# A change to a kernel

A Trainium2 kernel in Tile. Each change is traced through the code before it is run; then its result is given, and at the end why.

## The inputs

From the reference program:

~~~python
kernel_name = 'mk_gps_d1_gnn_r8_0d03de'
~~~

The reference program's inputs, by name, type and shape:

~~~text
x: float32 [6250, 256]
src: int32 [100000]
dst: int32 [100000]
L0_gnn_W1: float32 [256, 256]
L0_gnn_b1: float32 [256]
L0_gnn_W2: float32 [256, 256]
L0_gnn_b2: float32 [256]
L0_mix_kln_weight: float32 [8, 1, 32]
L0_mix_kln_bias: float32 [8, 1, 32]
L0_mix_vln_weight: float32 [8, 1, 32]
L0_mix_vln_bias: float32 [8, 1, 32]
L0_ffn_gate_w: float32 [256, 8]
L0_ffn_gate_b: float32 [8]
L0_ffn_w1: float32 [8, 256, 1024]
L0_ffn_b1: float32 [8, 1024]
L0_ffn_w2: float32 [8, 1024, 256]
L0_ffn_b2: float32 [8, 256]
~~~

## The kernel

This version passes the check below. Parts that the changes do not touch are left out, as marked.

~~~python
from contextlib import ExitStack
import concourse.bass as bass
import concourse.tile as tile
from concourse import mybir
from concourse._compat import with_exitstack
F32 = mybir.dt.float32
BF16 = mybir.dt.bfloat16
I32 = mybir.dt.int32
AF = mybir.ActivationFunctionType
OP = mybir.AluOpType
AX = mybir.AxisListType
ET = mybir.EngineType
P = 128
N = 6250
D = 256
NT = 49
LAST = N - (NT - 1) * P
G = 7
NG = NT // G
DZ = 3 * D
DW = DZ + 2
E_N = 100000
KTOP = 1 << 30
SR, SG = 98, 8
SW = SG * P
REM = E_N - (SR - 1) * SW
PSRC = 54 * P
PAD = 224.0
NB = NT
J0 = 22
JP = J0 // 2
NC = JP + 1
GT = 10
GE = GT * P
NW = NB * NC
SRT = (SR + 2) * SW
NSC = (E_N + P - 1) // P
AW = D + 1
RW = 2 * D + 2
NOV = (NT + 1) * P
H, HC = 8, 32
NE, F = 8, 1024
FC = F // P
CAP = 977
SLOTS = NE * CAP
CT = (CAP + P - 1) // P
CLAST = CAP - (CT - 1) * P
EPS = 1e-5
NZ = 19
NM = 8
NR = 2
FMAX = 3.4028234663852886e38
def rows(t):
    return P if t < NT - 1 else LAST
@with_exitstack
def gnn_mix_moe_kernel(ctx: ExitStack, tc: tile.TileContext, x, src, dst, w1t, b1g, w2t, b2g,
                       kw, kb, vw, vb, gate_w, gate_b, fw1, fb1, fw2, fb2, out):
    nc = tc.nc
    dram = ctx.enter_context(tc.tile_pool(name="dram", bufs=1, space=bass.MemoryType.DRAM))
    z_d = dram.tile([NT * P, DZ], BF16, name="z_d")
    srt_d = dram.tile([SRT], I32, name="srt_d")
    st_d = dram.tile([64 * NC, 1], I32, name="st_d")
    ovf_d = dram.tile([NOV, AW], F32, name="ovf_d")
    buf_d = dram.tile([SLOTS + NT * P, RW], F32, name="buf_d")
    const = ctx.enter_context(tc.tile_pool(name="const", bufs=1))
    jp = const.tile([P, P], I32, name="jp")
    nc.gpsimd.iota(jp, pattern=[[1, P]], base=0, channel_multiplier=-1)
    ident = const.tile([P, P], F32, name="ident")
    nc.vector.tensor_scalar(ident, jp, 0.0, None, op0=OP.is_equal)
    before = const.tile([P, P], BF16, name="before")
    nc.vector.tensor_scalar(before, jp, 0.0, None, op0=OP.is_gt)
    minus = const.tile([P, P], BF16, name="minus")
    nc.vector.tensor_scalar(minus, ident, -1.0, None, op0=OP.mult)
    ones_b = const.tile([P, P], BF16, name="ones_b")
    nc.vector.memset(ones_b, 1.0)
    ones_f = const.tile([P, P], F32, name="ones_f")
    nc.vector.memset(ones_f, 1.0)
    iot = const.tile([P, 2 * P], I32, name="iot")
    nc.gpsimd.iota(iot, pattern=[[1, 2 * P]], base=0, channel_multiplier=0)
    lane = const.tile([P, P], F32, name="lane")
    nc.vector.tensor_copy(lane, iot[:, :P])
    rev = const.tile([P, NE], F32, name="rev")
    nc.vector.tensor_scalar(rev, iot[:, :NE], -1.0, float(NE), op0=OP.mult, op1=OP.add)
    tok_i = const.tile([P, NT], I32, name="tok_i")
    nc.gpsimd.iota(tok_i, pattern=[[P, NT]], base=SLOTS, channel_multiplier=1)
    tok = const.tile([P, NT], F32, name="tok")
    nc.vector.tensor_copy(tok, tok_i)
    num = const.tile([P, NT], F32, name="num")
    nc.vector.tensor_scalar(num, tok, -float(SLOTS), None, op0=OP.add)
    eps = const.tile([P, 1], F32, name="eps")
    nc.vector.memset(eps, EPS)
    mv1 = const.tile([P, NT, 2], F32, name="mv1")
    rs1 = const.tile([P, NT], F32, name="rs1")
    nm1 = const.tile([P, NT], F32, name="nm1")
    st_r = const.tile([1, NW], I32, name="st_r")
    nscan = const.tile([1, 1], I32, name="nscan")
    gw = const.tile([P, 2, NE], F32, name="gw")
    gb = const.tile([P, NE], F32, name="gb")
    fb1_s = const.tile([P, NE * FC], F32, name="fb1_s")
    wc = const.tile([P, 2, D], F32, name="wc")
    bias = const.tile([P, D], F32, name="bias")
    kwc = const.tile([P, 2], F32, name="kwc")
    kbc = const.tile([P, 2], F32, name="kbc")
    vwr = const.tile([P, D], F32, name="vwr")
    vbr = const.tile([P, D], F32, name="vbr")
    wgt_p = ctx.enter_context(tc.tile_pool(name="wgt", bufs=2))
    zs_ = ExitStack()
    z_p = zs_.enter_context(tc.tile_pool(name="z", bufs=1))
    z_s = z_p.tile([P, J0, DW], BF16, name="z_s")
    def load_x(t, t0, n):
        full = n if t0 + n < NT else n - 1
        if full < n:
            nc.vector.memset(t[:, n - 1, :], 0.0)
        if full:
            nc.sync.dma_start(t[:, :full, :],
                              x[t0 * P:(t0 + full) * P, :].rearrange("(t p) d -> p t d", p=P))
        if full < n:
            nc.sync.dma_start(t[:LAST, n - 1, :], x[(NT - 1) * P:, :])
    with tc.tile_pool(name="early", bufs=1) as ep, tc.tile_pool(name="work", bufs=2) as wp, \
            tc.tile_pool(name="eps", bufs=1, space=bass.MemoryType.PSUM) as pp:
        s_i = ep.tile([SR, SW], I32, name="s_i")
        d_i = ep.tile([SR, SW], I32, name="d_i")
        for t, a, v, eng in ((s_i, src, PSRC, nc.sync), (d_i, dst, 0, nc.scalar)):
            nc.vector.memset(t[96:SR, REM:], v)
            eng.dma_start(t[:96, :], a[:96 * SW].rearrange("(r w) -> r w", w=SW))
            eng.dma_start(t[96:97, :], a[None, 96 * SW:97 * SW])
            eng.dma_start(t[97:98, :REM], a[None, 97 * SW:])
        w2s = ep.tile([P, 2, D], F32, name="w2s")
# ... lines 129 to 131 left out
        bias2 = ep.tile([P, D], F32, name="bias2")
# ... lines 133 to 141 left out
        zero = ep.tile([P, RW], F32, name="zero")
        nc.gpsimd.memset(zero, 0.0)
        nc.gpsimd.memset(zero[:, RW - 1:], float(NT * P))
        nz = SLOTS // P
        nc.scalar.dma_start(buf_d[:nz * P, :].rearrange("(t p) d -> p t d", p=P),
                            zero[:, None, :].to_broadcast([P, nz, RW]))
        nc.scalar.dma_start(buf_d[nz * P:SLOTS, :], zero[:SLOTS - nz * P, :])
        nc.scalar.dma_start(ovf_d.rearrange("(t p) d -> p t d", p=P),
                            zero[:, None, :AW].to_broadcast([P, NT + 1, AW]))
        padk = ep.tile([2, SW], F32, name="padk")
        nc.gpsimd.memset(padk, PAD)
        nc.scalar.dma_start(srt_d[SR * SW:].rearrange("(r w) -> r w", w=SW), padk.bitcast(I32))
        nc.gpsimd.memset(z_s[:, :, DZ:], 1.0)
        kx = ep.tile([SR, SW], F32, name="kx")
        ky = ep.tile([SR, SW], F32, name="ky")
        kxi, kyi = kx.bitcast(I32), ky.bitcast(I32)
        nc.vector.tensor_scalar(kyi, s_i, 7, 20, op0=OP.logical_shift_right, op1=OP.logical_shift_left)
        nc.vector.tensor_scalar(kxi, d_i, 7, KTOP, op0=OP.logical_shift_left, op1=OP.bitwise_or)
        nc.vector.tensor_tensor(kxi, kxi, kyi, op=OP.bitwise_or)
# ... lines 161 to 163 left out
        HS = SW // 2
        halves = (slice(0, HS), slice(HS, SW))
        def pairs(a, b, j, mirror=False):
            a = a.rearrange("r (m q) -> r m q", q=2 * j)
            b = b.rearrange("r (m q) -> r m q", q=2 * j)
            lo, hi = a[:, :, :j], a[:, :, j:]
            if mirror:
                hi = hi[:, :, ::-1]
            nc.vector.tensor_tensor(b[:, :, :j], lo, hi, op=OP.min)
            nc.vector.tensor_tensor(b[:, :, j:], lo, hi, op=OP.max)
        def step(j, mirror=False):
            nonlocal cur, oth
            pairs(cur, oth, j, mirror)
            cur, oth = oth, cur
        def last_steps():
            nonlocal cur, oth
            for hf in halves:
                a, b = cur, oth
                for j in (4, 2, 1):
                    pairs(a[:, hf], b[:, hf], j)
                    a, b = b, a
            cur, oth = oth, cur
        for k in range(10):
            step(1 << k, True)
            for i in reversed(range(3 if k == 9 else 0, k)):
                step(1 << i)
        last_steps()
        for q in range(1, 8):
            B = 1 << q
            h = B // 2
            pn = pp.tile([P, SG, P], F32, name="pn")
            pr = pp.tile([P, SG, P], F32, name="pr")
            for k, hf in enumerate(halves):
                nc.scalar.copy(oth[:, hf], cur[:, hf][:, ::-1])
                for g in range(4 * k, 4 * k + 4):
                    nc.tensor.transpose(pn[:, g, :SR], cur[:, g * P:(g + 1) * P], ident[:SR, :SR])
                for g in range(4 * k, 4 * k + 4):
                    nc.tensor.transpose(pr[:, (g + 4) % 8, :SR], oth[:, g * P:(g + 1) * P], ident[:SR, :SR])
            c, o = (ep.tile([P, SG, SR], F32, name=f"c{i}") for i in range(2))
            low = wp.tile([P, SG, 64], F32, name="low", bufs=1)
# ... lines 204 to 206 left out
            if nb:
# ... lines 208 to 211 left out
                for b in (slice(0, SG // 2), slice(SG // 2, SG)):
                    nc.scalar.copy(l[:, b], v[:, b, :, :h])
                    nc.vector.tensor_tensor(t[:, b, :, :h], l[:, b], w[:, b, :, h:][:, :, :, ::-1], op=OP.min)
                    nc.vector.tensor_tensor(t[:, b, :, h:], l[:, b, :, ::-1], w[:, b, :, h:], op=OP.max)
            n = max(0, rem - h)
            if n:
                i0 = s + B - rem
                l = low[:, :, nb * h:nb * h + n]
                nc.scalar.copy(l, pn[:, :, i0:i0 + n])
                nc.vector.tensor_tensor(c[:, :, i0:i0 + n], l, pr[:, :, s + h:SR][:, :, ::-1], op=OP.min)
                nc.vector.tensor_tensor(c[:, :, s + h:], l[:, :, ::-1], pr[:, :, s + h:SR], op=OP.max)
                if i0 > s:
                    nc.scalar.copy(c[:, :, s:i0], pn[:, :, s:i0])
            elif rem:
                nc.scalar.copy(c[:, :, s:], pn[:, :, s:SR])
            j = h // 2
            while j:
# ... lines 229 to 231 left out
                nc.vector.tensor_tensor(w[:, :, :, :j], v[:, :, :, :j], v[:, :, :, j:], op=OP.min)
                nc.vector.tensor_tensor(w[:, :, :, j:], v[:, :, :, :j], v[:, :, :, j:], op=OP.max)
                n = max(0, SR - s - j)
                if n:
                    nc.vector.tensor_tensor(o[:, :, s:s + n], c[:, :, s:s + n], c[:, :, s + j:], op=OP.min)
                    nc.vector.tensor_tensor(o[:, :, s + j:], c[:, :, s:s + n], c[:, :, s + j:], op=OP.max)
                e = min(s + j, SR)
                if e > s + n:
                    nc.scalar.copy(o[:, :, s + n:e], c[:, :, s + n:e])
                c, o = o, c
                j //= 2
# ... lines 243 to 245 left out
            pt = pp.tile([P, SG, P], F32, name="pn")
            lo = wp.tile([SR, SG, P // 2], F32, name="lo", bufs=1)
            u = cur.rearrange("r (g p) -> r g p", p=P)
            for k in range(2):
# ... lines 250 to 253 left out
                for g in range(4 * k, 4 * k + 4):
                    nc.tensor.transpose(pt[:SR, g, :], o[:, g, :], ident)
                nc.scalar.copy(lo[:, gs], pt[:SR, gs, :P // 2])
            for k in range(2):
                gs = slice(4 * k, 4 * k + 4)
                nc.vector.tensor_tensor(u[:, gs, :P // 2], lo[:, gs], pt[:SR, gs, P // 2:], op=OP.min)
                nc.vector.tensor_tensor(u[:, gs, P // 2:], lo[:, gs], pt[:SR, gs, P // 2:], op=OP.max)
            for i in (5, 4, 3):
                step(1 << i)
            last_steps()
        for r0, r1 in ((0, 96), (96, SR)):
            nc.sync.dma_start(srt_d[r0 * SW:r1 * SW].rearrange("(r w) -> r w", w=SW), cur.bitcast(I32)[r0:r1])
        nc.vector.tensor_add(bias, bias, bias2)
        HQ = 256
        dig = [ep.tile([SR, SW], BF16, name=f"dig{i}") for i in range(2)]
# ... lines 269 to 272 left out
        ph = pp.tile([P, 2 * NB], F32, name="ph")
        HC2 = slice(0, 2 * NC)
        for i in range(SW // (2 * HQ)):
            cs = slice(i * 2 * HQ, (i + 1) * 2 * HQ)
            hot = []
            for k, n in ((0, NB), (1, NC)):
                o1 = ep.tile([SR, 2, n, HQ], BF16, name=f"o1{k}")
                v = dig[k][:, cs].rearrange("r (h i) -> r h i", i=HQ)
                for u in range(n):
                    nc.vector.tensor_scalar(o1[:, :, u, :], v, float(u), None, op0=OP.is_equal)
                hot.append(o1.rearrange("r h u i -> r (h u) i"))
            for m in range(HQ):
                nc.tensor.matmul(ph[HC2], hot[1][:, :, m], hot[0][:, :, m], start=(i == 0 and m == 0),
                                 stop=(i == SW // (2 * HQ) - 1 and m == HQ - 1))
        pi = ep.tile([P, 1], I32, name="pi")
        nc.gpsimd.iota(pi, pattern=[[0, 1]], base=0, channel_multiplier=1)
        hf = ep.tile([P, 2], F32, name="hf")
        nc.vector.tensor_scalar(hf[:, 1:], pi, float(NC), None, op0=OP.is_ge)
        nc.vector.tensor_scalar(hf[:, :1], pi, float(NC), None, op0=OP.is_lt)
        pc_ = ep.tile([P, 1], F32, name="pc_")
        nc.vector.tensor_scalar(pc_, hf[:, 1:], -float(NC), None, op0=OP.mult)
        nc.vector.tensor_tensor(pc_, pc_, pi, op=OP.add)
        cnt = ep.tile([P, NB], F32, name="cnt")
        nc.vector.tensor_scalar(cnt[HC2], ph[HC2, :NB], hf[HC2, :1], None, op0=OP.mult)
        nc.vector.scalar_tensor_tensor(cnt[HC2], ph[HC2, NB:], hf[HC2, 1:], cnt[HC2], op0=OP.mult, op1=OP.add)
        cb = [ep.tile([P, NB + 1], F32, name=f"cb{i}") for i in range(2)]
# ... lines 299 to 307 left out
        less = ep.tile([P, NC], F32, name="less")
        nc.vector.tensor_scalar(less, lane[:, :NC], pc_, None, op0=OP.is_gt)
        same = ep.tile([P, NC], F32, name="same")
        nc.vector.tensor_scalar(same, lane[:, :NC], pc_, None, op0=OP.is_equal)
        pst = pp.tile([P, NB], F32, name="ph")
        nc.tensor.matmul(pst[:NC], ones_f[HC2, :NC], cb[0][HC2, :NB], start=True, stop=False)
        nc.tensor.matmul(pst[:NC], less[HC2], cnt[HC2], start=False, stop=True)
        st_i = ep.tile([NC, NB], I32, name="st_i")
        nc.vector.tensor_copy(st_i, pst[:NC])
        with nc.allow_non_contiguous_dma("a few hundred numbers"):
            nc.sync.dma_start(st_d[:NW].rearrange("(b c) o -> c (b o)", c=NC), st_i)
        nc.sync.dma_start(st_d[NW:].rearrange("n o -> o n"), padk.bitcast(I32)[:1, :(64 - NB) * NC])
        pcn = pp.tile([P, NB], F32, name="ph")
        nc.tensor.matmul(pcn[:NC], same[HC2], cnt[HC2], start=True, stop=True)
        room = ep.tile([P, 1], F32, name="room")
        nc.vector.tensor_scalar(room, pi, float(NC - 1), float(GE - P), op0=OP.is_equal, op1=OP.mult)
        nc.vector.tensor_scalar(room, room, float(P), None, op0=OP.add)
        ovr = ep.tile([P, NB], F32, name="ovr")
        nc.vector.tensor_scalar(ovr[:NC], pcn[:NC], room[:NC], None, op0=OP.is_gt)
        ovm = ep.tile([P, 1], F32, name="ovm")
        nc.vector.tensor_reduce(ovm[:NC], ovr[:NC], AX.X, OP.max)
        pov = pp.tile([P, 1], F32, name="ph")
        nc.tensor.matmul(pov[:1], ovm[:NC], ones_f[:NC, :1], start=True, stop=True)
        nc.vector.tensor_scalar(nscan, pov[:1], 0.0, float(NSC), op0=OP.is_gt, op1=OP.mult)
        nc.sync.dma_start(st_r, st_d[:NW].rearrange("n o -> o n"))
        for g in range(NG):
            gs = slice(g * G, (g + 1) * G)
            xg = wp.tile([P, G, D], F32, name="xg")
            load_x(xg, g * G, G)
            st6 = wp.tile([P, G, 6], F32, name="st6")
# ... lines 338 to 340 left out
            nc.scalar.activation(rs1[:, gs], mv1[:, gs, 1], AF.Sqrt, bias=eps)
            nc.vector.reciprocal(rs1[:, gs], rs1[:, gs])
            nc.vector.scalar_tensor_tensor(nm1[:, gs], mv1[:, gs, 0], -1.0, rs1[:, gs], op0=OP.mult,
                                           op1=OP.mult)
            for t in range(G):
                tt = g * G + t
                zr = z_s[:, tt, :] if tt < J0 else wp.tile([P, DW], BF16, name="zr", bufs=3)
                xn = wp.tile([P, D], F32, name="xn")
                nc.scalar.activation(xn, xg[:, t, :], AF.Identity, scale=rs1[:, tt:tt + 1],
                                     bias=nm1[:, tt:tt + 1])
                pT = pp.tile([P, 2, P], F32, name="pT")
                for c in range(2):
                    nc.tensor.transpose(pT[:, c, :], xn[:, c * P:(c + 1) * P], ident)
                xT = wp.tile([P, 2, P], F32, name="xT")
                nc.scalar.copy(xT, pT)
                pz = pp.tile([P, D], F32, name="pz", bufs=2)
                for c in range(2):
                    nc.tensor.matmul(pz, xT[:, c, :], w2s[:, c, :], start=(c == 0), stop=(c == 1))
                for k in range(3):
                    nc.scalar.copy(zr[:, k * D:(k + 1) * D], pz)
                    if k < 2:
                        nc.tensor.matmul(pz, minus, zr[:, k * D:(k + 1) * D], start=False, stop=True,
                                         skip_group_check=True)
                nc.sync.dma_start(z_d[tt * P:(tt + 1) * P, :], zr[:, :DZ])
    def add_rows(ps, lhsT, z, first, last):
        nc.tensor.matmul(ps[:, :AW], lhsT, z[:, 2 * D:DZ + 1], start=first, stop=False, skip_group_check=True)
        nc.tensor.matmul(ps[:, :D], lhsT, z[:, D:2 * D], start=False, stop=False, skip_group_check=True)
        nc.tensor.matmul(ps[:, :D], lhsT, z[:, :D], start=False, stop=last, skip_group_check=True)
    nit = nc.values_load(nscan[0:1, 0:1], min_val=0, max_val=NSC,
                         skip_runtime_bounds_check_because="zero or NSC by its arithmetic")
    with tc.tile_pool(name="over", bufs=1) as op, \
            tc.tile_pool(name="ops", bufs=1, space=bass.MemoryType.PSUM) as pp:
        own = op.tile([P, 1], I32, name="own")
        nc.gpsimd.iota(own, pattern=[[0, 1]], base=NT * P, channel_multiplier=1)
        ownf = op.tile([P, 1], F32, name="ownf")
        nc.vector.tensor_copy(ownf, own)
        rank = op.tile([P, 1], F32, name="rank")
        nc.vector.tensor_scalar(rank, ownf, -float(NT * P), None, op0=OP.add)
        with tc.For_i(0, nit) as i:
            key = op.tile([P, 1], I32, name="key")
            nc.sync.dma_start(key, srt_d[bass.ds(i * P, P)].rearrange("(p o) -> p o", o=1))
            ngb = op.tile([P, 1], I32, name="ngb")
            nc.vector.tensor_scalar(ngb, key, 7, (1 << 13) - 1, op0=OP.logical_shift_right, op1=OP.bitwise_and)
            bk = op.tile([P, 1], I32, name="bk")
            nc.vector.tensor_scalar(bk, key, 20, 63, op0=OP.logical_shift_right, op1=OP.bitwise_and)
            sr = op.tile([P, 1], I32, name="sr")
            nc.vector.tensor_scalar(sr, key, P - 1, None, op0=OP.bitwise_and)
            nc.vector.scalar_tensor_tensor(sr, bk, float(P), sr, op0=OP.mult, op1=OP.add)
            cl = op.tile([P, 1], I32, name="cl")
            nc.vector.tensor_scalar(cl, ngb, 8, None, op0=OP.logical_shift_right)
            cf = op.tile([P, 1], F32, name="cf")
            nc.vector.tensor_scalar(cf, cl, float(NC - 1), None, op0=OP.min)
            room = op.tile([P, 1], F32, name="room")
# ... lines 394 to 396 left out
            first = op.tile([P, 1], I32, name="first")
            nc.gpsimd.indirect_dma_start(out=first, out_offset=None, in_=st_d,
                                         in_offset=bass.IndirectOffsetOnAxis(ap=cl, axis=0))
            nc.vector.tensor_tensor(room, room, first, op=OP.add)
            on = op.tile([P, 1], F32, name="on")
            nc.vector.tensor_tensor(on, room, rank, op=OP.is_le)
            real = op.tile([P, 1], F32, name="real")
            nc.vector.tensor_scalar(real, sr, float(NT * P), None, op0=OP.is_lt)
            nc.vector.tensor_mul(on, on, real)
            tf = op.tile([P, 1], F32, name="tf")
# ... lines 407 to 409 left out
            ti = op.tile([P, 1], I32, name="ti")
            nc.vector.tensor_copy(ti, tf)
            wide = op.tile([P, P], F32, name="wide")
            nc.vector.tensor_scalar(wide, ones_f, tf, None, op0=OP.mult)
            pw = pp.tile([P, P], F32, name="pw")
            nc.tensor.transpose(pw, wide, ident)
            eqo = op.tile([P, P], BF16, name="eqo")
            nc.vector.tensor_scalar(eqo, pw, tf, None, op0=OP.is_equal)
            zo = op.tile([P, DW], BF16, name="zo")
            nc.vector.memset(zo[:, DZ:], 1.0)
            nc.gpsimd.indirect_dma_start(out=zo[:, :DZ], out_offset=None, in_=z_d,
                                         in_offset=bass.IndirectOffsetOnAxis(ap=ngb, axis=0))
            po = pp.tile([P, AW], F32, name="po")
            add_rows(po, eqo, zo, True, True)
            so = op.tile([P, AW], F32, name="so")
            nc.gpsimd.indirect_dma_start(out=so, out_offset=None, in_=ovf_d,
                                         in_offset=bass.IndirectOffsetOnAxis(ap=ti, axis=0))
            nc.vector.tensor_add(so, so, po)
            nc.gpsimd.indirect_dma_start(out=ovf_d, out_offset=bass.IndirectOffsetOnAxis(ap=ti, axis=0),
                                         in_=so, in_offset=None)
            nc.vector.tensor_scalar(rank, rank, float(P), None, op0=OP.add)
    def expert_weights(e):
        w1e = wgt_p.tile([P, 2, F], F32, name="w1e")
        nc.scalar.dma_start(w1e, fw1[e].rearrange("(c p) f -> p c f", p=P))
        w2e = wgt_p.tile([P, FC, D], F32, name="w2e")
        nc.scalar.dma_start(w2e, fw2[e].rearrange("(c p) d -> p c d", p=P))
        b2e = wgt_p.tile([P, D], F32, name="b2e")
        nc.scalar.dma_start(b2e, fb2[e:e + 1, :].to_broadcast([P, D]))
        return w1e, w2e, b2e
    with tc.tile_pool(name="gather", bufs=1) as ap_, tc.tile_pool(name="gwork", bufs=2) as wp, \
            tc.tile_pool(name="gps", bufs=1, space=bass.MemoryType.PSUM) as pp:
        lane_p = pp.tile([P, 2 * P], F32, name="lane_p")
        nc.vector.tensor_copy(lane_p, iot)
        base = ap_.tile([P, NW], I32, name="base")
        nc.gpsimd.iota(base, pattern=[[32, NB], [1, NC]], base=0, channel_multiplier=0)
        nc.vector.tensor_scalar(base, base, 15, KTOP, op0=OP.logical_shift_left, op1=OP.bitwise_or)
        def edges(b0, nb):
            kg = ap_.tile([P, G, GT], I32, name="kg", bufs=2)
            kc = ap_.tile([G * NC, P], I32, name="kc", bufs=2)
            for b in range(nb):
# ... lines 450 to 452 left out
                for c in range(NC):
                    nc.sync.dma_start(kc[b * NC + c:b * NC + c + 1, :], srt_d[None, bass.ds(offs[c], P)])
                nc.sync.dma_start(kg[:, b, :],
                                  srt_d[bass.ds(offs[JP], GE)].rearrange("(p t) -> p t", t=GT))
            pk = pp.tile([P, G * NC], F32, name="pc", bufs=2)
            n = nb * NC
            nc.tensor.transpose(pk[:, :n], kc.bitcast(F32)[:n], ident[:n, :n])
            ci = ap_.tile([P, G * NC], I32, name="ci", bufs=2)
            nvl = ap_.tile([P, G * NC], F32, name="nvl", bufs=2)
            sll = ap_.tile([P, G * NC], F32, name="sll", bufs=2)
# ... lines 463 to 468 left out
            idx = ap_.tile([P, G, GT], I32, name="idx", bufs=2)
            nc.vector.tensor_scalar(idx[:, :nb], kg[:, :nb], 7, (1 << 13) - 1, op0=OP.logical_shift_right,
                                    op1=OP.bitwise_and)
            sn = ap_.tile([P, G, GT], I32, name="sn", bufs=2)
# ... lines 473 to 476 left out
            lf = ap_.tile([P, G, GT], F32, name="lf", bufs=2)
            for b in range(nb):
                nc.vector.tensor_scalar(lf[:, b, :], sn[:, b, :], -float((b0 + b) * P + (KTOP >> 13)), None,
                                        op0=OP.add)
            return [(idx[:, b, :], lf[:, b, :, None], nvl[:, b * NC:b * NC + JP, None],
                     sll[:, b * NC:b * NC + JP, None]) for b in range(nb)]
        batches = [(0, 1), (1, 2), (3, 4)] + [(g * G, G) for g in range(1, NG)]
        at_hand = []
        def bucket_edges(b):
            if not at_hand:
                at_hand.extend(edges(*batches.pop(0)))
            mine = at_hand.pop(0)
            if not at_hand and batches:
                at_hand.extend(edges(*batches.pop(0)))
            return mine
        zb = []
        for i in range(NZ):
            zt = ap_.tile([P, DW], BF16, name=f"zb{i}")
            nc.gpsimd.memset(zt[:, DZ:], 1.0)
            zb.append(zt)
        def bucket(b):
            ov = wp.tile([P, AW], F32, name="ov")
            nc.sync.dma_start(ov, ovf_d[b * P:(b + 1) * P, :])
            idx, lf, nvl, sll = bucket_edges(b)
            on = wp.tile([P, JP, 2 * P], BF16, name="on")
            nc.vector.tensor_tensor(on, lane_p[:, None, :].to_broadcast([P, JP, 2 * P]),
                                    nvl.to_broadcast([P, JP, 2 * P]), op=OP.is_equal)
            od = wp.tile([P, JP, P], BF16, name="od")
            nc.vector.tensor_tensor(od, lane_p[:, None, :P].to_broadcast([P, JP, P]),
                                    sll.to_broadcast([P, JP, P]), op=OP.is_equal)
            og = wp.tile([P, GT, P], BF16, name="og")
            nc.vector.tensor_tensor(og, lane_p[:, None, :P].to_broadcast([P, GT, P]),
                                    lf.to_broadcast([P, GT, P]), op=OP.is_equal)
            pa = pp.tile([P, AW], F32, name="pa", bufs=2)
            def counts(j0):
                n = min(4, J0 - j0)
                pc = pp.tile([P, 4, P], F32, name="pc", bufs=2)
                for j in range(j0, j0 + n):
                    nc.tensor.matmul(pc[:, j - j0, :], on[:, j // 2, (j % 2) * P:(j % 2 + 1) * P],
                                     od[:, j // 2, :], start=True, stop=True, skip_group_check=True)
                cn = wp.tile([P, 4, P], BF16, name="cn", bufs=3)
                nc.scalar.copy(cn[:, :n, :], pc[:, :n, :])
                return cn
            ahead_c = counts(0)
            for j0 in range(0, J0, 4):
                cn = ahead_c
                if j0 + 4 < J0:
                    ahead_c = counts(j0 + 4)
                for j in range(j0, min(j0 + 4, J0)):
                    add_rows(pa, cn[:, j - j0, :], z_s[:, j, :], j == 0, False)
            for t in range(GT):
                zt = zb[(b * GT + t) % NZ]
                nc.gpsimd.indirect_dma_start(
                    out=zt[:, :DZ], out_offset=None, in_=z_d,
                    in_offset=bass.IndirectOffsetOnAxis(ap=idx[:, t:t + 1], axis=0))
                add_rows(pa, og[:, t, :], zt, False, t == GT - 1)
            nc.vector.tensor_add(ov, ov, pa)
            rc = wp.tile([P, 1], F32, name="rc", bufs=4)
            nc.vector.tensor_scalar(rc, ov[:, D:], 1.0, None, op0=OP.max)
            nc.vector.reciprocal(rc, rc)
            mean = ap_.tile([P, D], F32, name="mean", bufs=NM)
            nc.scalar.activation(mean, ov[:, :D], AF.Copy, scale=rc)
            return mean
        def norm1(o, xt, tt):
            nc.scalar.activation(o, xt, AF.Identity, scale=rs1[:, tt:tt + 1], bias=nm1[:, tt:tt + 1])
        first_means = []
        with tc.tile_pool(name="mix", bufs=1) as mp, \
                tc.tile_pool(name="mps", bufs=1, space=bass.MemoryType.PSUM) as mpp:
            pS = [mpp.tile([P, P + 1], F32, name=f"pS{c}") for c in range(2)]
            for g in range(NG):
                xg = mp.tile([P, G, D], F32, name="xg")
                load_x(xg, g * G, G)
                u = mp.tile([P, G * 2, P + 1], F32, name="u")
                nc.gpsimd.memset(u[:, :, P:], 1.0)
                for t in range(G):
                    norm1(u[:, 2 * t:2 * t + 2, :P], xg[:, t, :].rearrange("p (c k) -> p c k", c=2), g * G + t)
                uh = u[:, :, :P].rearrange("p k (h e) -> p k h e", e=HC)
                hs = [P, G * 2, P // HC]
                m = wp.tile(hs, F32, name="m")
# ... lines 556 to 560 left out
                sd = wp.tile(hs, F32, name="sd")
# ... lines 562 to 566 left out
                for k in range(2 * G):
                    nc.tensor.matmul(pS[k % 2], u[:, k, :P], u[:, k, :], start=(g == 0 and k < 2),
                                     stop=(g == NG - 1 and k >= 2 * G - 2))
                if g < NM - 1:
                    first_means.append(bucket(g))
            for c in range(2):
                cs = slice(c * P, (c + 1) * P)
                kwc1, kbc1 = kwc[:, c:c + 1], kbc[:, c:c + 1]
                su = mp.tile([P, P], F32, name="su")
                nc.vector.tensor_scalar(su, ones_f, pS[c][:, P:P + 1], None, op0=OP.mult)
                psr = mpp.tile([P, P], F32, name="psr")
                nc.tensor.matmul(psr, su, ident, start=True, stop=True)
                a = mp.tile([P, P], F32, name=f"a{c}")
                nc.vector.tensor_scalar(a, psr, kbc1, None, op0=OP.mult)
                nc.vector.scalar_tensor_tensor(a, pS[c][:, :P], kwc1, a, op0=OP.mult, op1=OP.add)
                nc.vector.tensor_mul(a, a, vwr[:, cs])
                k1 = mp.tile([P, 2], F32, name=f"k1{c}")
# ... lines 584 to 586 left out
                nc.vector.scalar_tensor_tensor(a, vbr[:, cs], k1[:, 1:2], a, op0=OP.mult, op1=OP.add)
                for h in range(4):
                    r = slice(h * HC, (h + 1) * HC)
                    w = wc[r, c, c * P + h * HC:c * P + (h + 1) * HC]
                    nc.vector.scalar_tensor_tensor(w, a[r, r], 1.0 / N, w, op0=OP.mult, op1=OP.add)
                nc.vector.tensor_add(wc[:, c, cs], wc[:, c, cs], ident)
        ahead = [expert_weights(e) for e in range(2)]
        ebase = ap_.tile([P, NT + 1, NE], F32, name="ebase")
        nc.vector.memset(ebase[:, 0, :], 0.0)
        with tc.tile_pool(name="lps", bufs=1, space=bass.MemoryType.PSUM) as lp:
            for g in range(NG):
                gs = slice(g * G, (g + 1) * G)
                st6 = wp.tile([P, G, 6], F32, name="st6")
                mv = wp.tile([P, G, 2], F32, name="mv")
                row = wp.tile([P, G, RW], F32, name="row", bufs=NR)
                hn = row[:, :, :D]
                for t in range(G):
                    tt = g * G + t
                    mean = first_means.pop(0) if first_means else bucket(tt)
                    xt = row[:, t, D:2 * D]
                    load_x(row[:, t:t + 1, D:2 * D], tt, 1)
                    xn = wp.tile([P, D], F32, name="xn")
                    norm1(xn, xt, tt)
                    pT = lp.tile([P, 2, P], F32, name="pT")
                    for c in range(2):
                        nc.tensor.transpose(pT[:, c, :], xn[:, c * P:(c + 1) * P], ident)
                    xT = wp.tile([P, 2, P], F32, name="xT")
                    nc.scalar.copy(xT, pT)
                    py = lp.tile([P, D], F32, name="py")
                    for c in range(2):
                        nc.tensor.matmul(py, xT[:, c, :], wc[:, c, :], start=(c == 0), stop=(c == 1))
                    nc.vector.tensor_add(xt, xt, bias)
                    nc.vector.tensor_add(xt, xt, py)
# ... lines 620 to 622 left out
                rs = wp.tile([P, G], F32, name="rs")
                nc.scalar.activation(rs, mv[:, :, 1], AF.Sqrt, bias=eps)
                nc.vector.reciprocal(rs, rs)
                lgr = lp.tile([P, 3, G * NE], F32, name="lgr")
                lgp = lgr[:, 0, :].rearrange("p (t e) -> p t e", e=NE)
                rkp = lgr[:, 1:, :]
                for t in range(G):
                    nc.vector.tensor_scalar(hn[:, t, :], row[:, t, D:2 * D], mv[:, t, 0:1], rs[:, t:t + 1],
                                            op0=OP.subtract, op1=OP.mult)
                    pT = lp.tile([P, 2, P], F32, name="pT")
                    for c in range(2):
                        nc.tensor.transpose(pT[:, c, :], hn[:, t, c * P:(c + 1) * P], ident)
                    hT = wp.tile([P, 2, P], F32, name="hT")
                    nc.scalar.copy(hT, pT)
                    for c in range(2):
                        nc.tensor.matmul(lgp[:, t, :], hT[:, c, :], gw[:, c, :], start=(c == 0), stop=(c == 1),
                                         skip_group_check=True)
                shape = [P, G, NE]
                lg = wp.tile(shape, F32, name="lg")
                nc.vector.tensor_add(lg, lgp, gb[:, None, :].to_broadcast(shape))
                mx = wp.tile([P, G], F32, name="mx")
                nc.vector.tensor_reduce(mx, lg, AX.X, OP.max)
                mxb = mx[:, :, None].to_broadcast(shape)
                eq = wp.tile(shape, F32, name="eq")
                nc.vector.tensor_tensor(eq, lg, mxb, op=OP.is_equal)
                nc.vector.tensor_mul(eq, eq, rev[:, None, :].to_broadcast(shape))
                sel = wp.tile([P, G], F32, name="sel")
                nc.vector.tensor_reduce(sel, eq, AX.X, OP.max)
                oh = wp.tile(shape, BF16, name="ohe")
                nc.vector.tensor_tensor(oh, rev[:, None, :].to_broadcast(shape),
# ... lines 653 to 655 left out
                prb = wp.tile([P, G], F32, name="prb")
                nc.vector.tensor_reduce(prb, lg, AX.X, OP.add)
                nc.vector.reciprocal(prb, prb)
                oh2 = oh.rearrange("p t e -> p (t e)")
                nc.tensor.matmul(rkp[:, 0, :], before, oh2, start=True, stop=True,
                                 skip_group_check=True)
                nc.tensor.matmul(rkp[:, 1, :], ones_b, oh2, start=True, stop=True,
                                 skip_group_check=True)
                for t in range(G):
                    tt = g * G + t
                    nc.vector.tensor_add(ebase[:, tt + 1, :], ebase[:, tt, :], rkp[:, 1, t * NE:(t + 1) * NE])
                pv = wp.tile(shape, F32, name="pv")
                nc.vector.tensor_add(pv, rkp[:, 0, :].rearrange("p (t e) -> p t e", e=NE), ebase[:, gs, :])
                nc.vector.tensor_mul(pv, pv, oh)
                pos = wp.tile([P, G], F32, name="pose")
                nc.vector.tensor_reduce(pos, pv, AX.X, OP.add)
                kept = wp.tile([P, G], F32, name="kept")
# ... lines 673 to 675 left out
                first = wp.tile([P, G], F32, name="first")
                nc.vector.tensor_scalar(first, sel, -float(CAP), float(NE * CAP), op0=OP.mult, op1=OP.add)
                sl = wp.tile([P, G], F32, name="sl")
                nc.vector.scalar_tensor_tensor(sl, pos, float(CAP - 1), first, op0=OP.min, op1=OP.add)
                nc.vector.tensor_sub(sl, sl, tok[:, gs])
                nc.vector.tensor_mul(sl, sl, kept)
                slot_s = wp.tile([P, G], I32, name="slot_s")
                nc.vector.tensor_add(slot_s, sl, tok[:, gs])
                full = G if g < NG - 1 else G - 1
                r0 = g * G * P
                nc.sync.dma_start(out[r0:r0 + full * P, :].rearrange("(t p) d -> p t d", p=P),
                                  row[:, :full, D:2 * D])
                if full < G:
                    nc.sync.dma_start(out[(NT - 1) * P:, :], row[:LAST, G - 1, D:2 * D])
                for t in range(G):
                    r = rows(g * G + t)
# ... lines 692 to 697 left out
    with tc.tile_pool(name="ffn", bufs=2) as wp, \
            tc.tile_pool(name="fps", bufs=1, space=bass.MemoryType.PSUM) as pp:
        for e in range(NE):
            w1e, w2e, b2e = ahead.pop(0)
            bt = wp.tile([P, CT, RW], F32, name="bt")
# ... lines 703 to 706 left out
            bT = wp.tile([P, 2, CAP], F32, name="bT")
            for t in range(CT):
                n = P if t < CT - 1 else CLAST
                pT = pp.tile([P, 2, P], F32, name="pT", bufs=2)
# ... lines 711 to 713 left out
            hm = wp.tile([P, FC, CAP], F32, name="hm")
            half = (CAP + 1) // 2
            for f in range(FC):
                for c0, c1 in ((0, half), (half, CAP)):
                    pu = pp.tile([P, half], F32, name="pu", bufs=3)
# ... lines 719 to 723 left out
            tki = wp.tile([P, CT], I32, name="tki")
            nc.vector.tensor_copy(tki[:, :CT - 1], bt[:, :CT - 1, RW - 1])
            nc.vector.tensor_copy(tki[:CLAST, CT - 1:], bt[:CLAST, CT - 1:, RW - 1])
            for t in range(CT):
                n = P if t < CT - 1 else CLAST
                pd = pp.tile([P, D], F32, name="pd", bufs=2)
# ... lines 730 to 732 left out
                yt = wp.tile([P, D], F32, name="yt", bufs=3)
                nc.vector.tensor_add(yt[:n], pd[:n], b2e[:n])
                nc.vector.tensor_scalar(yt[:n], yt[:n], bt[:n, t, RW - 2:RW - 1], None, op0=OP.mult)
                lim = wp.tile([P, D], F32, name="lim", bufs=3)
                low = wp.tile([P, D], F32, name="low")
                ok = wp.tile([P, D], I32, name="ok")
# ... lines 739 to 751 left out
_IN = [
# ... lines 753 to 761 left out
_LAY = {
# ... lines 763 to 767 left out
def kernel(**inputs):
# ... lines 769 to 773 left out
    for name, given, lay in _IN:
        a = _np.ascontiguousarray(_LAY[lay](_np.asarray(inputs[given])))
        arrays[f"in_{name}_dram"] = a
        args[name] = nc.dram_tensor(f"in_{name}_dram", a.shape, mybir.dt.from_np(a.dtype),
                                    kind="ExternalInput").ap()
    out = nc.dram_tensor("out_dram", (N, D), F32, kind="ExternalOutput").ap()
# ... lines 780 to 784 left out
~~~

## The check

Each version is built for the chip and then run in the instruction-level simulator with its race detector on. The run must end, and the outputs must be finite and agree with the reference within bounds. A version can fail by a data race, a semaphore race, a deadlock, NaN or inf, wrong values, a read of memory that it has not written, or a refusal by the build. The simulator fills memory that was never written with NaN and refuses most reads of bytes that still belong to an earlier tile. Tile gives a tile its slot at its first write; tiles of one tag take their slots in the order in which the code first writes them, while other ready work may be reordered; a deadlock over slots is found when the kernel is built.

## Change 1, to the kernel above

~~~diff
--- before.py
+++ after.py
@@ -5,6 +5,7 @@
 from concourse._compat import with_exitstack
 F32 = mybir.dt.float32
 BF16 = mybir.dt.bfloat16
+F32R = mybir.dt.float32r
 I32 = mybir.dt.int32
 AF = mybir.ActivationFunctionType
 OP = mybir.AluOpType
@@ -17,7 +18,7 @@
 LAST = N - (NT - 1) * P
 G = 7
 NG = NT // G
-DZ = 3 * D
+DZ = 2 * D
 DW = DZ + 2
 E_N = 100000
 KTOP = 1 << 30
@@ -27,15 +28,15 @@
 PSRC = 54 * P
 PAD = 224.0
 NB = NT
-J0 = 22
+J0 = 24
 JP = J0 // 2
 NC = JP + 1
-GT = 10
+GT = 9
 GE = GT * P
 NW = NB * NC
 SRT = (SR + 2) * SW
 NSC = (E_N + P - 1) // P
-AW = D + 1
+AW = D + 2
 RW = 2 * D + 2
 NOV = (NT + 1) * P
 H, HC = 8, 32
@@ -46,7 +47,7 @@
 CT = (CAP + P - 1) // P
 CLAST = CAP - (CT - 1) * P
 EPS = 1e-5
-NZ = 19
+NZ = 10
 NM = 8
 NR = 2
 FMAX = 3.4028234663852886e38
@@ -57,7 +58,7 @@
                        kw, kb, vw, vb, gate_w, gate_b, fw1, fb1, fw2, fb2, out):
     nc = tc.nc
     dram = ctx.enter_context(tc.tile_pool(name="dram", bufs=1, space=bass.MemoryType.DRAM))
-    z_d = dram.tile([NT * P, DZ], BF16, name="z_d")
+    z_d = dram.tile([NT * P, DZ], F32, name="z_d")
     srt_d = dram.tile([SRT], I32, name="srt_d")
     st_d = dram.tile([64 * NC, 1], I32, name="st_d")
     ovf_d = dram.tile([NOV, AW], F32, name="ovf_d")
@@ -69,7 +70,7 @@
     nc.vector.tensor_scalar(ident, jp, 0.0, None, op0=OP.is_equal)
     before = const.tile([P, P], BF16, name="before")
     nc.vector.tensor_scalar(before, jp, 0.0, None, op0=OP.is_gt)
-    minus = const.tile([P, P], BF16, name="minus")
+    minus = const.tile([P, P], F32R, name="minus")
     nc.vector.tensor_scalar(minus, ident, -1.0, None, op0=OP.mult)
     ones_b = const.tile([P, P], BF16, name="ones_b")
     nc.vector.memset(ones_b, 1.0)
@@ -103,10 +104,9 @@
     kbc = const.tile([P, 2], F32, name="kbc")
     vwr = const.tile([P, D], F32, name="vwr")
     vbr = const.tile([P, D], F32, name="vbr")
-    wgt_p = ctx.enter_context(tc.tile_pool(name="wgt", bufs=2))
     zs_ = ExitStack()
     z_p = zs_.enter_context(tc.tile_pool(name="z", bufs=1))
-    z_s = z_p.tile([P, J0, DW], BF16, name="z_s")
+    z_s = z_p.tile([P, J0, DW], F32R, name="z_s")
     def load_x(t, t0, n):
         full = n if t0 + n < NT else n - 1
         if full < n:
@@ -151,7 +151,7 @@
         padk = ep.tile([2, SW], F32, name="padk")
         nc.gpsimd.memset(padk, PAD)
         nc.scalar.dma_start(srt_d[SR * SW:].rearrange("(r w) -> r w", w=SW), padk.bitcast(I32))
-        nc.gpsimd.memset(z_s[:, :, DZ:], 1.0)
+        nc.gpsimd.memset(z_s.bitcast(F32)[:, :, DZ:], 1.0)
         kx = ep.tile([SR, SW], F32, name="kx")
         ky = ep.tile([SR, SW], F32, name="ky")
         kxi, kyi = kx.bitcast(I32), ky.bitcast(I32)
@@ -344,7 +344,7 @@
                                            op1=OP.mult)
             for t in range(G):
                 tt = g * G + t
-                zr = z_s[:, tt, :] if tt < J0 else wp.tile([P, DW], BF16, name="zr", bufs=3)
+                zr = z_s[:, tt, :] if tt < J0 else wp.tile([P, DW], F32R, name="zr", bufs=3)
                 xn = wp.tile([P, D], F32, name="xn")
                 nc.scalar.activation(xn, xg[:, t, :], AF.Identity, scale=rs1[:, tt:tt + 1],
                                      bias=nm1[:, tt:tt + 1])
@@ -356,15 +356,12 @@
                 pz = pp.tile([P, D], F32, name="pz", bufs=2)
                 for c in range(2):
                     nc.tensor.matmul(pz, xT[:, c, :], w2s[:, c, :], start=(c == 0), stop=(c == 1))
-                for k in range(3):
-                    nc.scalar.copy(zr[:, k * D:(k + 1) * D], pz)
-                    if k < 2:
-                        nc.tensor.matmul(pz, minus, zr[:, k * D:(k + 1) * D], start=False, stop=True,
-                                         skip_group_check=True)
-                nc.sync.dma_start(z_d[tt * P:(tt + 1) * P, :], zr[:, :DZ])
+                nc.scalar.copy(zr[:, :D], pz)
+                nc.tensor.matmul(pz, minus, zr[:, :D], start=False, stop=True, skip_group_check=True)
+                nc.scalar.copy(zr[:, D:DZ], pz)
+                nc.sync.dma_start(z_d[tt * P:(tt + 1) * P, :], zr.bitcast(F32)[:, :DZ])
     def add_rows(ps, lhsT, z, first, last):
-        nc.tensor.matmul(ps[:, :AW], lhsT, z[:, 2 * D:DZ + 1], start=first, stop=False, skip_group_check=True)
-        nc.tensor.matmul(ps[:, :D], lhsT, z[:, D:2 * D], start=False, stop=False, skip_group_check=True)
+        nc.tensor.matmul(ps[:, :AW], lhsT, z[:, D:], start=first, stop=False, skip_group_check=True)
         nc.tensor.matmul(ps[:, :D], lhsT, z[:, :D], start=False, stop=last, skip_group_check=True)
     nit = nc.values_load(nscan[0:1, 0:1], min_val=0, max_val=NSC,
                          skip_runtime_bounds_check_because="zero or NSC by its arithmetic")
@@ -413,11 +410,11 @@
             nc.vector.tensor_scalar(wide, ones_f, tf, None, op0=OP.mult)
             pw = pp.tile([P, P], F32, name="pw")
             nc.tensor.transpose(pw, wide, ident)
-            eqo = op.tile([P, P], BF16, name="eqo")
+            eqo = op.tile([P, P], F32R, name="eqo")
             nc.vector.tensor_scalar(eqo, pw, tf, None, op0=OP.is_equal)
-            zo = op.tile([P, DW], BF16, name="zo")
-            nc.vector.memset(zo[:, DZ:], 1.0)
-            nc.gpsimd.indirect_dma_start(out=zo[:, :DZ], out_offset=None, in_=z_d,
+            zo = op.tile([P, DW], F32R, name="zo")
+            nc.vector.memset(zo.bitcast(F32)[:, DZ:], 1.0)
+            nc.gpsimd.indirect_dma_start(out=zo.bitcast(F32)[:, :DZ], out_offset=None, in_=z_d,
                                          in_offset=bass.IndirectOffsetOnAxis(ap=ngb, axis=0))
             po = pp.tile([P, AW], F32, name="po")
             add_rows(po, eqo, zo, True, True)
@@ -491,8 +488,8 @@
             return mine
         zb = []
         for i in range(NZ):
-            zt = ap_.tile([P, DW], BF16, name=f"zb{i}")
-            nc.gpsimd.memset(zt[:, DZ:], 1.0)
+            zt = ap_.tile([P, DW], F32R, name=f"zb{i}")
+            nc.gpsimd.memset(zt.bitcast(F32)[:, DZ:], 1.0)
             zb.append(zt)
         def bucket(b):
             ov = wp.tile([P, AW], F32, name="ov")
@@ -504,7 +501,7 @@
             od = wp.tile([P, JP, P], BF16, name="od")
             nc.vector.tensor_tensor(od, lane_p[:, None, :P].to_broadcast([P, JP, P]),
                                     sll.to_broadcast([P, JP, P]), op=OP.is_equal)
-            og = wp.tile([P, GT, P], BF16, name="og")
+            og = wp.tile([P, GT, P], F32R, name="og")
             nc.vector.tensor_tensor(og, lane_p[:, None, :P].to_broadcast([P, GT, P]),
                                     lf.to_broadcast([P, GT, P]), op=OP.is_equal)
             pa = pp.tile([P, AW], F32, name="pa", bufs=2)
@@ -514,25 +511,28 @@
                 for j in range(j0, j0 + n):
                     nc.tensor.matmul(pc[:, j - j0, :], on[:, j // 2, (j % 2) * P:(j % 2 + 1) * P],
                                      od[:, j // 2, :], start=True, stop=True, skip_group_check=True)
-                cn = wp.tile([P, 4, P], BF16, name="cn", bufs=3)
+                cn = wp.tile([P, 4, P], F32R, name="cn", bufs=3)
                 nc.scalar.copy(cn[:, :n, :], pc[:, :n, :])
                 return cn
-            ahead_c = counts(0)
+            ahead_c = [counts(j0) for j0 in (0, 4)]
+            t0 = 0
             for j0 in range(0, J0, 4):
-                cn = ahead_c
-                if j0 + 4 < J0:
-                    ahead_c = counts(j0 + 4)
+                t1 = GT * (j0 + 4) // J0 if j0 + 4 < J0 else GT
+                for t in range(t0, t1):
+                    zt = zb[(b * GT + t) % NZ]
+                    nc.gpsimd.indirect_dma_start(
+                        out=zt.bitcast(F32)[:, :DZ], out_offset=None, in_=z_d,
+                        in_offset=bass.IndirectOffsetOnAxis(ap=idx[:, t:t + 1], axis=0))
+                    add_rows(pa, og[:, t, :], zt, t == 0, False)
+                t0 = t1
+                cn = ahead_c.pop(0)
+                if j0 + 8 < J0:
+                    ahead_c.append(counts(j0 + 8))
                 for j in range(j0, min(j0 + 4, J0)):
-                    add_rows(pa, cn[:, j - j0, :], z_s[:, j, :], j == 0, False)
-            for t in range(GT):
-                zt = zb[(b * GT + t) % NZ]
-                nc.gpsimd.indirect_dma_start(
-                    out=zt[:, :DZ], out_offset=None, in_=z_d,
-                    in_offset=bass.IndirectOffsetOnAxis(ap=idx[:, t:t + 1], axis=0))
-                add_rows(pa, og[:, t, :], zt, False, t == GT - 1)
+                    add_rows(pa, cn[:, j - j0, :], z_s[:, j, :], False, j == J0 - 1)
             nc.vector.tensor_add(ov, ov, pa)
             rc = wp.tile([P, 1], F32, name="rc", bufs=4)
-            nc.vector.tensor_scalar(rc, ov[:, D:], 1.0, None, op0=OP.max)
+            nc.vector.tensor_scalar(rc, ov[:, D:D + 1], 1.0, None, op0=OP.max)
             nc.vector.reciprocal(rc, rc)
             mean = ap_.tile([P, D], F32, name="mean", bufs=NM)
             nc.scalar.activation(mean, ov[:, :D], AF.Copy, scale=rc)
@@ -590,6 +590,7 @@
                     w = wc[r, c, c * P + h * HC:c * P + (h + 1) * HC]
                     nc.vector.scalar_tensor_tensor(w, a[r, r], 1.0 / N, w, op0=OP.mult, op1=OP.add)
                 nc.vector.tensor_add(wc[:, c, cs], wc[:, c, cs], ident)
+        wgt_p = ctx.enter_context(tc.tile_pool(name="wgt", bufs=2, side="right"))
         ahead = [expert_weights(e) for e in range(2)]
         ebase = ap_.tile([P, NT + 1, NE], F32, name="ebase")
         nc.vector.memset(ebase[:, 0, :], 0.0)
~~~

### Trace

1. Hunks in order.
- `F32R` alias added.
- `DZ` 768→512, `DW`=514; `J0`=24, `JP`=12, `NC`=13, `GT`=9, `GE`=1152, `NW`=637, `AW`=258, `NZ`=10.
- `z_d` becomes F32 [6272, 512]; `minus` becomes F32R.
- `wgt_p` leaves the top; `z_s` becomes F32R [128, 24, 514].
- The ones columns of `z_s`, `zo`, `zb` are set through `.bitcast(F32)`.
- The `z` split goes from three bf16 pieces to two F32R pieces; the store reads `zr.bitcast(F32)`.
- `add_rows` has two matmuls; the first streams `z[:, D:]`.
- `eqo`, `zo`, `zt`, `og`, `cn` become F32R; gathers write `zo.bitcast(F32)` and `zt.bitcast(F32)`.
- `bucket`: two `counts` ahead (tags `pc` bufs 2, `cn` bufs 3), gathers interleaved, `start`/`stop` moved; `rc` reads `ov[:, D:D + 1]`.
- `wgt_p` is opened on `ctx` with `side="right"` inside the `gather`/`gwork`/`gps` block.

2. Shapes of `add_rows`. `z[:, D:]` is 514−256 = 258 columns, and `ps[:, :AW]` is 258. That is 1032 bytes, inside one 2 KiB bank. Column 256 and 257 come from the ones columns 512 and 513. `rc` needs one column and gets `ov[:, D:D + 1]`. `zero[:, None, :AW]` lies within RW = 514 and avoids column 513, so `ovf_d` starts at zero. Widths 258 and 256 are both even.

3. Accumulation flags in `pa`. `t1 = GT * (j0 + 4) // J0`: j0=0 gives 36//24=1; 4 gives 3; 8 gives 4; 12 gives 6; 16 gives 7; j0=20 has 24<24 false, so 9. Ranges are [0,1), [1,3), [3,4), [4,6), [6,7), [7,9): all nine gathers, once each. Is a `start=True` matmul first? At j0=0, t=0 runs before any `cn` matmul with `t == 0` true, and it covers 258 columns. The Trainium skill (PSUM — Partial Sum Buffer) states that a first matmul clears the written-bits of its own bank only. The `counts` matmuls go to `pc`, a separate tile in another bank, so `pa` keeps its bits. `stop` falls on j=23, the last one issued.

4. Slots of `cn` and `pc`. `counts(0)` and `counts(4)` take two of three `cn` slots. At j0=0, `counts(8)` takes the third, then `cn(0)` is read. At j0=4, `counts(12)` needs the slot of `cn(0)`, whose readers were written at j0=0. Appends stop when `j0 + 8 < J0` fails (j0=16, 20); six made, six popped. Each `pc` of `counts` is released by its `nc.scalar.copy`. Can the copy wait on a PE matmul queued behind a `pc` wait? For its `cn` slot, the copy into `cn(12)` waits only on j0=0 matmuls, which precede `counts(12)`. No cycle arises.

5. Ring `zb`. Index `(b * 9 + t) % 10`: b=0 uses 0..8, b=1 uses 9,0..7, b=48 uses 432%10=2 onward. Each `zt` is a fixed tile; the gather and its matmuls are adjacent in the code, so Tile's tracked read-then-write order covers reuse. The `bitcast` views name the same tiles and the same 4-byte offsets, 512..513 for the memset.

6. Bucket capacity. Cells of 256 neighbours (`ngb >> 8`): 12 cells cover 3072 nodes, matching `J0`·128 = 3072. Mean edges per cell: 100000/49 · 256/6250 ≈ 84 against 128. Last cell: 2041 · 3178/6250 ≈ 1038 against 1152; overflow goes through the `For_i` loop, and `room` uses `GE - P`. `HC2` = 26 partitions; `kc` has `G * NC` = 91 ≤ 128; `padk[:1, :15*13=195]` is within 1024. The `srt_d` reads of 1152 words past an offset fit in the two padding rows. The lines that form `offs`, `nvl`, `sll` in `edges` are left out and are not judged here.

7. Precision. `zr[:, :D]` holds the rounded value, `minus` subtracts it from `pz`, and `zr[:, D:DZ]` holds the remainder. Counts in `cn` and 0/1 in `og` are small integers. The sum of two pieces is close to fp32; wrong values are not indicated.

8. SBUF in the gather phase, per partition. `z_s` 24·514·4 = 49344 B (was 33880). `zb` 10·2056 = 20560 (was 29260). `og` 2·4608, `cn` 3·2048, `on` 2·6144, `od` 2·3072. `wgt` is 2·17408 = 34816 B and is now absent during `early` and `mix`. In the `lps` phase the net growth is about 15464 − 8700 + 4096 + 3072 + 1536 ≈ 15.5 KiB, with `row` 28784 and `mean` 8192; the visible total is near 185 KiB, under about 208 KiB. The `early` phase loses 34816 and gains, among others, 15464 plus `zr` 1548. Space does not refuse on the printed lines.

9. Pool order. `wgt_p` is entered on `ctx`, so it outlives `ap_` and `wp`, which were opened earlier and close first. `side="right"` places it on the other end of SBUF from those pools. How the builder treats this nesting is not stated; it remains an open risk of refusal.

10. Legality of F32R operands. Every changed matmul has both operands F32R: `minus`×`zr`, `eqo`×`zo`, `og`×`zt`, `cn`×`z_s`. Who writes those bytes, and as which type?
- `minus`, `eqo`, `og`, `cn`, `zr[:, :DZ]`: engine writes with F32R output.
- `zt[:, :DZ]`, `zo[:, :DZ]`: `indirect_dma_start(out=zt.bitcast(F32)[:, :DZ], ... in_=z_d)`, F32 to F32.
- Columns 512..513: `memset(...bitcast(F32)..., 1.0)`, an F32 write.
The Trainium skill (DMA: Bandwidth & Descriptors) states that a float32r destination always counts as a cast, done only on the GpSimd path. So float32r is a type produced by conversion, and the bitcast avoids that conversion. The matmul `add_rows(pa, og[:, t, :], zt, ...)` then reads as F32R bytes whose only writer wrote plain F32. The same holds for `z[:, D:]` of `z_s`, where the ones come from an F32 memset, and for `zo` in the loop. The values would be representable, but the declared type of the producer differs from the type the matmul consumes. The store `zr.bitcast(F32)` on `nc.sync` is a plain F32 copy and is legal. The Trainium skill does not say in words that this mismatch is refused.

11. `bitcast` on `zr`. For tt<24 `zr` is the slice `z_s[:, tt, :]`; both types are 4 bytes, so the view keeps its shape. Columns 0..511 are written by the two copies before the store. For tt≥24 columns 512..513 of `zr` stay unwritten and `[:, :DZ]` excludes them.

12. Weighing. Steps 2 to 8 and 11 close on printed lines: no race, deadlock, unwritten read or flag fault. What stays open sits at build time, ahead of any run: F32R matmul operands `zt`, `zo` and the ones columns written under F32 (step 10), with the out-of-order `wgt_p` pool (step 9) second. Both would be met on every schedule if enforced. The forecast is a refusal by the build at the F32R matmuls in `add_rows`; if those are accepted, the version likely passes.

Verdict before the run: the build refuses it (chance of passing: 40 in 100).

### Result

The version passed the check. It also gave the right result on a Trainium2 chip.

## Why change 1 passed

A near version was refused by the build:

~~~text
AssertionError: memset: ap has dtype dt.float32r, which MEMSET cannot write (the compiler back end fails NEFF generation with NCC_IXCG864, an ISA check); memset a float32 bitcast of the access pattern instead, ap.bitcast(dt.float32), which fills it with the constant's float32 bits (a float32r matmul truncates the low 12 mantissa bits of whatever the tile holds)
  line 779, in kernel: gnn_mix_moe_kernel(tc, out=out, **args)
  line 155, in gnn_mix_moe_kernel: nc.gpsimd.memset(z_s[:, :, DZ:], 1.0)
~~~

From that version to this one (the hunks that bear on the fault; 6 others are left out):

~~~diff
--- before.py
+++ after.py
@@ -153,5 +152,5 @@
         nc.gpsimd.memset(padk, PAD)
         nc.scalar.dma_start(srt_d[SR * SW:].rearrange("(r w) -> r w", w=SW), padk.bitcast(I32))
-        nc.gpsimd.memset(z_s[:, :, DZ:], 1.0)
+        nc.gpsimd.memset(z_s.bitcast(F32)[:, :, DZ:], 1.0)
         kx = ep.tile([SR, SW], F32, name="kx")
         ky = ep.tile([SR, SW], F32, name="ky")
@@ -415,6 +414,6 @@
             nc.vector.tensor_scalar(eqo, pw, tf, None, op0=OP.is_equal)
             zo = op.tile([P, DW], F32R, name="zo")
-            nc.vector.memset(zo[:, DZ:], 1.0)
-            nc.gpsimd.indirect_dma_start(out=zo[:, :DZ], out_offset=None, in_=z_d,
+            nc.vector.memset(zo.bitcast(F32)[:, DZ:], 1.0)
+            nc.gpsimd.indirect_dma_start(out=zo.bitcast(F32)[:, :DZ], out_offset=None, in_=z_d,
                                          in_offset=bass.IndirectOffsetOnAxis(ap=ngb, axis=0))
             po = pp.tile([P, AW], F32, name="po")
@@ -491,5 +490,5 @@
         for i in range(NZ):
             zt = ap_.tile([P, DW], F32R, name=f"zb{i}")
-            nc.gpsimd.memset(zt[:, DZ:], 1.0)
+            nc.gpsimd.memset(zt.bitcast(F32)[:, DZ:], 1.0)
             zb.append(zt)
         def bucket(b):
~~~

The place most open to refusal is the ones columns 512 and 513 of the new F32R tiles `z_s`, `zo` and `zb`. The deciding rule comes from the near version's message. MEMSET cannot write an access pattern of dtype float32r, and the message names a memset of a float32 bitcast as the accepted form.

The near version kept `nc.gpsimd.memset(z_s[:, :, DZ:], 1.0)` and was refused on that line. The same line was safe in the original kernel because `z_s` was BF16. This version writes `nc.gpsimd.memset(z_s.bitcast(F32)[:, :, DZ:], 1.0)`, and does the same for `zo` and `zt`. Their plain forms would likely be refused alike; the build stopped earlier, so that is not run.

The message also gives the values on the reading side: a float32r matmul takes whatever the tile holds and truncates the low 12 mantissa bits. The constant 1.0 has none of those bits set, so the count column `ov[:, D:D + 1]` stays exact. The gathers into `zo.bitcast(F32)` and `zt.bitcast(F32)` copy the bits of both pieces unchanged. `minus` subtracts the first piece as the matmul sees it, so the remainder in `zr[:, D:DZ]` holds what that piece leaves out of `pz`. The chip run gave the right result.

The trace in hindsight. Step 10 took a true remark for a fault: "the declared type of the producer differs from the type the matmul consumes." It assumed the build refuses this difference for the memsets and gathers here. The cited DMA rule says which queue may write a float32r destination. The printed code showed each instruction with consistent operands: F32 views for memsets and DMAs, tiles declared F32R for both matmul operands, four bytes either way. Step 12 still ranked the unsupported suspicion above a pass. The second suspicion, `wgt_p` with `side="right"` in step 9, was no fault: the passing version has it.

Step 8 miscounted. Its growth sums to 15468 B, about 15.1 KiB. "Near 185 KiB" is low: its listed tiles give 175488 B, and `const`, `base`, `ebase`, the `edges` tiles, `ov`, `xn`, `xT` and `hT` raise that to about 202 KiB. Space was tighter than stated.

To carry over. When a matmul operand tile changes to float32r, check that every memset into it goes through a float32 bitcast, since the build refuses the plain form. Bytes written through such a view by a memset, or here by the gathers from `z_d`, are a legal matmul input; check also whether the values survive the loss of the low 12 mantissa bits.
